# A change to a kernel

A Trainium2 kernel in raw Bass. Each change is traced through the code before it is run; then its result is given, and at the end why.

## The inputs

From the reference program:

~~~python
kernel_name = 'mk_vit_tower_d1_tok_img768_r4_7cfedf'
~~~

The reference program's inputs, by name, type and shape:

~~~text
x: float32 [64, 12, 224, 224]
L0_tok_channel_weights: float32 [12, 192]
L0_attn_w_qkv: float32 [192, 576]
L0_attn_w_proj: float32 [192, 192]
L0_attn_b_proj: float32 [192]
L0_ffn_router_w: float32 [8, 192]
L0_ffn_w1: float32 [8, 192, 768]
L0_ffn_b1: float32 [8, 768]
L0_ffn_w2: float32 [8, 768, 192]
L0_ffn_b2: float32 [8, 192]
~~~

## The kernel

This version passes the check below. Parts that the changes do not touch are left out, as marked.

~~~python
from contextlib import ExitStack
import numpy as np
import concourse.bass as bass
from concourse import mybir
ALU = mybir.AluOpType
ACT = mybir.ActivationFunctionType
F32 = mybir.dt.float32
F32R = mybir.dt.float32r
BF16 = mybir.dt.bfloat16
I32 = mybir.dt.int32
U32 = mybir.dt.uint32
AX = mybir.AxisListType
B, C, IMG, PATCH = 64, 12, 224, 16
G = IMG // PATCH
NTOK = G * G
E = 192
HEADS, HD = 12, 16
NE, FF = 8, 768
EPS = 1e-5
IPS = 4
STEPS = B // IPS
TOK = NTOK // 2
NT = 2 * IPS
EIGHTH = PATCH * PATCH // 8
GROUPS = IPS * C // 16
NSUM = GROUPS * NTOK
U = C + 1
NF = U * (U + 1) // 2
FOFF = [sum(U - a for a in range(i)) for i in range(U)]
HV = HD + 1
NV = HEADS * HV
ATT = E + U
KA = (ATT + 1) // 2
KB = ATT - KA
RES = E + NE
ROW = E + NE + 1
T = 512
TP = T // 128
MC = FF // 128
KH = E // 2
KB1 = E - 128
HF = FF // 2
FB = 5
TOKENS = B * NTOK
CAP = TOKENS + T
IDLE = NE * CAP
CHUNKS = 14
XSLOTS = 7
HALVES = 2
SUMS = NSUM // (CHUNKS * HALVES)
TILES_PER_STEP = 3
PRO = 4
WIDE = 4
MIDDLE = (STEPS - PRO + WIDE) * TILES_PER_STEP
SURE = (STEPS - PRO + 2) * TILES_PER_STEP
TU = TP // 2
TAIL = 3
TILES = MIDDLE + TAIL * TILES_PER_STEP
def halves_left():
    left = (2 * TOKENS - T * SURE + NE * (128 * TU - 1)) // (128 * TU)
    for _ in range(SURE, MIDDLE):
        left = max(left - 2, min(left, NE) - 1)
    return left
for _s in range(PRO, STEPS):
    assert 2 * NTOK * IPS * _s - T * (TILES_PER_STEP * (_s - PRO + 1) + 1) > NE * (T - 1)
assert 2 * NTOK * IPS * (PRO - 1) - T > NE * (T - 1)
assert 2 * TOKENS - T * (SURE - 1) > NE * (T - 1)
assert halves_left() <= TILES - MIDDLE
_C = {}
_W = 0
for _n, _w in (("ident", 128), ("mixinit", 2 * IPS * C), ("spread", IPS * C), ("block", IPS * C),
               ("self", 2 * NF), ("selg", 4 * NF),
               ("e00", U), ("wvinit", NV), ("iota", NE), ("base", NE), ("ids", NT),
               ("tri", 128)):
    _C[_n] = (_W, _w)
    _W += _w
CONSTS = _W
def constants():
    c = np.zeros((128, CONSTS), np.float32)
    def put(name, a, rows):
        o, w = _C[name]
        c[:rows, o:o + w] = np.asarray(a, np.float32).reshape(rows, w)
    put("ident", np.eye(128), 128)
    w = IPS * C
    put("mixinit", np.eye(w, 2 * w), w)
    put("spread", np.tile(np.eye(C), (1, IPS)), C)
    put("block", np.kron(np.eye(IPS), np.ones((C, C))), w)
    first = np.zeros((U, NF))
    second = np.zeros((U, NF))
    once = np.ones(NF)
    for i in range(U):
        for k in range(i, U):
            f = FOFF[i] + k - i
            first[i, f] = second[k, f] = 1
            if i == k:
                once[f] = 0.5
    put("self", np.concatenate([first * once, second], 1), U)
    put("selg", np.concatenate([first * once, second, second * once, first], 1), U)
    e00 = np.zeros((U, U))
    e00[0, 0] = 1
    put("e00", e00, U)
    wv = np.zeros((U, HEADS, HV))
    wv[0, :, HD] = 1
    put("wvinit", wv, U)
    put("iota", np.tile(np.arange(NE), (128, 1)), 128)
    put("base", np.tile(np.arange(NE) * CAP, (128, 1)), 128)
    t = np.arange(NT)
    put("ids", (t % IPS) * NTOK + (t // IPS) * TOK + np.arange(TOK)[:, None], TOK)
    put("tri", np.arange(TOK)[:, None] < np.where(np.arange(128) < TOK, np.arange(128), 0), TOK)
    pad = np.arange(TOKENS, TOKENS + T, dtype=np.int32).reshape(128, TP)
    return c, pad
STEP_ALONE = """S3 P P P P P P P P P P P P P P P P S4 S5 P P S6.0 S6.1 P S6.2 P S6.3 S7.0 P P S7.1 P P S8.0 P S8.1 P S8.2 P P S8.3
    T1 S10 T2 R V.0 V.1 S11 V.2 V.3 S9 Q0 Q1 Q2 Q3""".split()
ORDER = [
    """S1 M2 S2 L J P N0 N1 P N2 X0 M3 W0 X1 S3 P N3 Z0 P S4 P M4 P S5 P M5 W1 P Z1 I B S6.0 Y N4 S6.1 N5""".split(),
    """M0 S6.2 M1 S6.3 P M2 X0 S7.0 N0 S7.1 P N1 M3 S8.0 X1 N2 P S8.1 N3 W0 <F <A P S8.2 M4 Z0 S8.3 P P L B M5 J W1
       S10 R Z1 V.0 V.1 P""".split(),
    """M0 S11 <N4 V.2 <N5 V.3 <Y S9 P M1 P M2 <I W0 N0 X0 P Z0 M3 N1 P N2 P X1 W1 M4 P P L B I P Z1 P M5 P
       <F Q0 H3 Q1 H6 Q2 H8 Q3 H9 <A""".split(),
    """M0 <Y <N3 P <N4 P <N5 <J P M1 H5 <F <A""".split(),
]
LAST = """S3 P P P P P P P P P P S4 S5 P P P G0 S6.0 S6.1 S6.2 S6.3 S7.0 P S7.1 P G4 P P S8.0 S8.1 S8.2 S8.3 S10
    R V.0 V.1 V.2 P V.3 P P P S11 P G2 G1 S9 Q0 P Q1 Q2 Q3 P G3 P P P P""".split()
TAIL_ORDER = [
    """N0 M2 X0 W0 Z0 M3 X1 L B J N1 M4 M5 W1 Z1""".split(),
    """M0 M1 <N2 <Y M2 <N3 <N4 <N5 <I N0 N1 X0 M3 L B X1 N2 J M4 I W0 Z0 W1 Z1 M5 <F <A N3 N4 N5""".split(),
    """M0 <Y <F <A M1 M2 X0 W0 Z0 N0 M3 X1 N1 M4 M5 N2 L B J F A N3 N4 I W1 Z1 N5 Y""".split(),
    """M0 M1""".split(),
]
PARTS = CHUNKS * HALVES
LOW_BY_DVE = (0, 1, 2)
assert STEP_ALONE.count("P") == sum(o.count("P") for o in ORDER) == LAST.count("P") == PARTS
def vit_layer(nc, x, cw, w_qkv, w_proj, b_proj, router, w1, b1, w2, b2, consts, padids, out):
    rows_d = nc.dram_tensor("rows_d", [IDLE + T, ROW], F32, kind="Internal").ap()
    b2_d = nc.dram_tensor("b2_d", [NE, 3, E], BF16, kind="Internal").ap()
    with ExitStack() as ctx:
        def sb(name, shape, dt=F32):
            return ctx.enter_context(nc.sbuf_tensor(name, shape, dt))
        def sem(name):
            return ctx.enter_context(nc.semaphore(name))
        ps = ctx.enter_context(nc.psum_tensor("ps", [128, 8, 512], F32))
        cst = sb("cst", [128, CONSTS])
        tri = sb("tri", [TOK, 128], BF16)
        ones = sb("ones", [128, 128], BF16)
        mix = cst[0:IPS * C, _C["mixinit"][0]:_C["mixinit"][0] + 2 * IPS * C]
        small = sb("small", [C, 4])
        smallr = sb("smallr", [NE, 4])
        resA = sb("resA", [KA, RES])
        resB = sb("resB", [KB, RES])
        score = sb("score", [NF, HEADS, NF])
        b2s = sb("b2s", [NE, 3, E], BF16)
        pad = sb("pad", [128, TP, ROW])
        padi = sb("padi", [128, TP], I32)
        xbuf = sb("xbuf", [128, XSLOTS, HALVES, SUMS, EIGHTH])
        red = sb("red", [128, NSUM])
        mixg = sb("mixg", [128, GROUPS, 2 * IPS * C])
        prod = sb("prod", [TOK, NT, C])
        var1 = sb("var1", [TOK, NT])
        rstd1 = sb("rstd1", [TOK, NT])
        newton = sb("newton", [TOK, 2, NT])
        phi = sb("phi", [TOK, NT, NF])
        gts = sb("gts", [U, IPS, NF])
        phiT = sb("phiT", [NF, NT * TOK])
        gws = sb("gws", [NF, IPS, NV])
        us = sb("us", [NF, HEADS, IPS, HV])
        rden = sb("rden", [TOK, 2, HEADS])
        att = sb("att", [TOK, NT, ATT])
        attA = sb("attA", [KA, NT * TOK])
        attB = sb("attB", [KB, NT * TOK])
        h1s = sb("h1s", [TOK, NT, RES])
        stats = sb("stats", [TOK, NT, 6])
        mv = sb("mv", [TOK, NT, 2])
        var2 = sb("var2", [TOK, NT])
        rstd2 = sb("rstd2", [TOK, NT])
        shift2 = sb("shift2", [TOK, NT])
        top = sb("top", [TOK, NT, NE])
        topi = sb("topi", [TOK, NT, NE], U32)
        gap = sb("gap", [TOK, NT])
        th = sb("th", [TOK, NT])
        idxf = sb("idxf", [TOK, 2, NT])
        hot = sb("hot", [TOK, 2 * NT, NE])
        hotw = sb("hotw", [TOK, 2 * NT, NE])
        gk = sb("gk", [TOK, 2, NT])
        mask = sb("mask", [TOK, (NT + 1) * NE], BF16)
        ids = sb("ids", [TOK, NT])
        base = sb("base", [128, NE])
        sloti = sb("sloti", [TOK, 2 * NT], I32)
        rows = sb("rows", [TOK, NT, ROW])
        endi = sb("endi", [1, NE], I32)
        cons = sb("cons", [128, NE])
        pend = sb("pend", [128, NE])
        pmax = sb("pmax", [128, NE])
        pidx = sb("pidx", [128, NE], U32)
        pick = sb("pick", [128, 8])
        hotE = sb("hotE", [128, 3, NE])
        tmpE = sb("tmpE", [128, NE])
        seli = sb("seli", [1, 3, 2], I32)
        avail = sb("avail", [128, NE])
        xr = sb("xr", [128, 3, TP, ROW])
        w1r = sb("w1r", [128, 3, 2, 2, HF])
        w1h = sb("w1h", [128, 2, FF], F32R)
        w1l = sb("w1l", [128, 2, FF], F32R)
        w2a = sb("w2a", [128, NE, MC, E])
        b1s = sb("b1s", [128, 3, MC])
        b2t = sb("b2t", [128, 3, E], BF16)
        xh = sb("xh", [128, 3, T], F32R)
        xl = sb("xl", [128, 3, T], F32R)
        xb = sb("xb", [128, 3, T], F32R)
        hid = sb("hid", [128, 3, T])
        ridx = sb("ridx", [128, 3, TP], I32)
        gmul = sb("gmul", [128, TP, NE])
        gate = sb("gate", [128, 3, TP])
        ys = sb("ys", [128, 3, TP, E])
        def part_of(t):
            flat = t.rearrange("p a b -> p (a b)") if len(t.shape) == 3 else t.rearrange("p a b c -> p (a b c)")
            used = [0]
            def view(rows, *dims):
                n = int(np.prod(dims))
                used[0] += n
                v = flat[0:rows, used[0] - n:used[0]]
                names = " ".join("abc"[:len(dims)])
                return v.rearrange(f"p ({names}) -> p {names}", **{k: d for k, d in zip("abc", dims)})
            return view
        in_hid, in_xr = part_of(hid[:]), part_of(xr[:])
        repeat = in_hid(IPS * C, IPS * C * 8)
        resT = in_hid(KH, 4, KA)
        qk = in_hid(HD, 2, HEADS, U)
        atmp = in_hid(NF, 2, NF)
        amat = in_hid(U, HEADS, U)
        afac = in_xr(NF, 2, 2 * NF).rearrange("p a (b f) -> p a b f", b=2)
        cws, cwc, rts = in_xr(C, E), in_xr(C, E), in_xr(NE, E)
        b2f = in_xr(NE, 2, E)
        gram, cwT, rtT = in_xr(C, C + IPS * C), in_xr(KH, 2, U), in_xr(KH, 2, NE)
        pos = prod[:].rearrange("p t c -> p (t c)")[:, 0:NT * NE]
        bmat = ys[0:U].rearrange("p a n e -> p (a n e)")[:, 0:HEADS * 2 * NF].rearrange("p (h f) -> p h f", h=HEADS)
        wqkv = w1r[0:KH].rearrange("p b q a f -> p (b q a f)")[:, 0:2 * 3 * E].rearrange("p (a f) -> p a f", a=2)
        def const(name, rows=128):
            o, w = _C[name]
            return cst[0:rows, o:o + w]
        d_cst, d_cw, d_w, d_b2, d_pad = sem("d_cst"), sem("d_cw"), sem("d_w"), sem("d_b2"), sem("d_pad")
        d_x = [sem(f"d_x{i}") for i in range(XSLOTS)]
        d_h1, d_scat, d_add = sem("d_h1"), sem("d_scat"), sem("d_add")
        d_rows = [sem(f"d_rows{i}") for i in range(3)]
        d_w1 = [sem(f"d_w1_{i}") for i in range(3)]
        d_late = [sem(f"d_late{i}") for i in range(3)]
        d_w2 = sem("d_w2")
        SETUP = {
            "pool": ["zeros", "fills", "pad"],
            "dve": ["copies", "cwc", "router", "cwT", "rtT", "gram", "wide", "mix", "mixg", "b2", "amat"]
                   + [f"score{h}" for h in range(HEADS)] + ["score"],
            "act": ["resT", "logits", "values", "qk", "bmat"] + [f"factors{h}" for h in range(HEADS)],
            "pe": ["turned", "gram", "wide", "blocks", "mixg", "turned_res", "logits", "values", "qk", "amat", "bmat"]
                  + [f"factors{h}" for h in range(HEADS)],
        }
        s_set = {e: sem(f"set_{e}") for e in SETUP}
        def given(engine, name, ins):
            ins.then_inc(s_set[engine], 1)
        def set_wait(eng, engine, name):
            eng.wait_ge(s_set[engine], SETUP[engine].index(name) + 1)
        s_dve = sem("dve_step")
        s_dvs = sem("dve_setup")
        s_dvp = sem("dve_pick")
        s_dvg = sem("dve_gate")
        s_pooled = sem("pooled")
        s_mix = sem("mix_ready")
        s_phi = sem("phi_ready")
        s_g, s_phT = sem("moments_ready"), sem("phiT_turned")
        s_gts, s_phTs = sem("moments_copied"), sem("phiT_copied")
        s_gw, s_gws = sem("gw_ready"), sem("gw_copied")
        s_u, s_us = sem("u_ready"), sem("u_copied")
        s_num, s_att = sem("num_ready"), sem("att_ready")
        s_turn, s_tA, s_tB = sem("att_turned"), sem("attT_by_act"), sem("attT_by_dve")
        s_res, s_h1 = sem("residual_ready"), sem("residual_copied")
        s_gap, s_th, s_norm = sem("gap_ready"), sem("tanh_ready"), sem("rows_normalised")
        s_mask, s_rank = sem("mask_ready"), sem("rank_ready")
        s_slots = sem("slots_ready")
        s_pick = sem("tile_picked")
        s_free = sem("adds_landed")
        s_idx = sem("row_numbers_kept")
        s_xt, s_xa, s_xd = sem("rows_turned"), sem("xT_by_act"), sem("xT_by_dve")
        s_w1h, s_w1l = sem("w1_high_ready"), sem("w1_low_ready")
        s_h, s_hT = sem("hidden_ready"), sem("hidden_gelu")
        s_n, s_y, s_ys = sem("chunk_added"), sem("y_ready"), sem("y_scaled")
        s_gate = sem("gate_ready")
        s_avail = sem("lists_counted")
        s_waits = sem("waits_passed")
        s_ends = sem("list_ends_ready")
        NUMB, TURN, RESB = (1, 2, 0, 1), (2, 0, 1, 2), (0, 1, 2, 0)
        USES = ("M0", "M1", "M2", "X0", "M3", "X1", "M4", "M5")
        def bank(b, name):
            return 3 + (len(USES) * b + USES.index(name)) % 3
        in_tail = [False]
        at_end = [False]
        rank_bank, lone = [2], [False]
        def groups(j):
            if isinstance(j, int):
                return TP if j < MIDDLE else TU
            return TU if in_tail[0] else TP
        def ybank(g, b, n):
            return 6 + n // 2 if g == TP else (0, 6, 7)[b % 3]
        def yout(g, b, n):
            return ps[:, ybank(g, b, n), (n % 2) * E:(n % 2 + 1) * E]
        def adds_before(j):
            if groups(j) == TP:
                return j * (16 * TP) + 16 * TP
            return (j - MIDDLE) * (16 * TU) + 16 * TP * (MIDDLE + 1)
        def factors(h):
            return ps[0:NF, 3 + h % FB, 0:4 * NF].rearrange("p (a b f) -> p b a f", a=2, b=2)
        now = [0, -1]
        def loads_to(ahead, each):
            return (now[0] + (now[1] + ahead) // TILES_PER_STEP) * each + each
        wv3 = const("wvinit", U).rearrange("p (h v) -> p h v", h=HEADS)
        outv = out[0:TOKENS].rearrange("(b h p) e -> b p h e", h=2, p=TOK)
        def tiles_do(eng, handlers, s=None, i=None, with_tiles=True, with_step=True, pooling=True, last=False):
            part = 0
            lone[0] = not with_tiles and not last
            rank_bank[0] = 6 if lone[0] else 2
            lists = [LAST if last else STEP_ALONE]
            if with_tiles:
                lists = TAIL_ORDER if at_end[0] else ORDER
            for b, names in enumerate(lists):
                for name in names:
# ... lines 323 to 332 left out
                    elif with_step:
                        stage, quarter = (name.split(".") + [""])[0:2] if name[0] != "Q" else ("Q", name[1:])
                        if stage in handlers:
                            handlers[stage](s, *([int(quarter)] if quarter else []))
# ... lines 337 to 354 left out
        def after_first(s):
            return not isinstance(s, int) or s > 0
        def later(stage):
            return lambda s, *a: stage(s, *a) if after_first(s) else None
        def wait_first(eng, signal, value):
            eng.wait_ge(signal, value)
            eng.sem_inc(s_waits, 1)
        block = ctx.enter_context(nc.Block())
        @block.sync
        def _(sp):
            sp.dma_start(cst[:], consts).then_inc(d_cst, 16)
            def load_chunk(s, k):
                sp.dma_start(xbuf[:, k % XSLOTS].rearrange("p h n w -> p (h n w)"),
                             x[bass.ds(s * (CHUNKS * 128) + k * 128, 128)]).then_inc(d_x[k % XSLOTS], 16)
# ... lines 369 to 394 left out
            def P(s, p):
                k = p // HALVES + XSLOTS
                if p % HALVES == HALVES - 1 and (k < CHUNKS or steps_left[0]):
                    sp.wait_ge(s_pooled, s * PARTS + PARTS + p + 1)
                    load_chunk(s + 1 + k // CHUNKS, k % CHUNKS)
            def load_rows(j, buf, listed, first=False):
                wait_first(sp, s_pick, j + 1)
                row = sp.value_load(seli[0:1, buf, 1:2], min_val=0, max_val=IDLE)
                if not first:
                    wait_first(sp, s_xt, j * 2 - 2)
                    wait_first(sp, s_idx, j - 1)
                wait_first(sp, d_scat, listed * (32 * NT))
                sp.wait_ge(d_h1, listed * 32)
                g = groups(j)
                sp.dma_start(xr[:, buf, 0:g], rows_d[bass.ds(row, 128 * g)]
                             .rearrange("(p n) c -> p n c", n=g)).then_inc(d_rows[buf], 16)
# ... lines 411 to 426 left out
            def B(j, b):
                load_rows(j + 2, (b + 2) % 3, listed[0])
            def J(j, b):
                load_w1(j + 2, (b + 2) % 3)
            def S10(s):
                if isinstance(s, int) and s < PRO - 1:
                    for e in range(s * NE // (PRO - 1), (s + 1) * NE // (PRO - 1)):
                        sp.dma_start(w2a[:, e].rearrange("p m f -> p (m f)"), w2[e]).then_inc(d_w2, 16)
                sp.wait_ge(s_h1, s * IPS + IPS)
                for hf in range(2):
                    sp.dma_start(outv[bass.ds(s * IPS, IPS), :, hf].rearrange("b p e -> p b e"),
                                 h1s[:, hf * IPS:(hf + 1) * IPS, 0:E]).then_inc(d_h1, 16)
            def G4(s):
                for j in range(2):
                    load_rows(j, j, PRO - 1, first=True)
                    load_w1(j, j, first=True)
            handlers = {"P": P, "B": B, "J": J, "S10": S10, "G4": G4}
            for s in range(PRO):
                tiles_do(sp, handlers, s=s, with_tiles=False, last=s == PRO - 1)
# ... lines 446 to 486 left out
            def Q(s, q):
                if q == 0:
                    wait_first(pool, s_norm, s * 4 + 4)
                    wait_first(pool, s_slots, s + 1)
                elif lone[0]:
                    wait_first(pool, (s_gts, s_us, s_tA)[q - 1], (s + 2, s + 2, s * 2 + 3)[q - 1])
                for t in (2 * q, 2 * q + 1):
                    for k in range(2):
                        pool.indirect_dma_start(
                            rows_d, bass.IndirectOffsetOnAxis(ap=sloti[:, k * NT + t:k * NT + t + 1], axis=0),
                            rows[:, t, :], None).then_inc(d_scat, 16)
            def F(j, b):
                pool.wait_ge(d_add, adds_before(j))
                pool.sem_inc(s_free, 1)
            def A(j, b):
                g = groups(j)
                pool.wait_ge(s_idx, j + 1)
                wait_first(pool, s_ys, j * TP + 2 * TP)
                for n in range(g):
                    pool.indirect_dma_start(
                        out, bass.IndirectOffsetOnAxis(ap=ridx[:, b, n:n + 1], axis=0),
                        ys[:, b, n, :], None, compute_op=ALU.add).then_inc(d_add, 16)
            def H(j, b, m):
                if not at_end[0]:
                    wait_first(pool, s_h, j * MC + m + 1)
            def Z(j, b, q):
                if at_end[0] or b in LOW_BY_DVE:
                    return
                nb = (b + 1) % 3
                cols = slice(q * FF // 2, (q + 1) * FF // 2)
                if q == 0 and b - 1 in LOW_BY_DVE:
                    pool.wait_ge(s_w1l, j * 2 + 2)
                pool.wait_ge(s_w1h, j * 2 + 3 + q)
                nc.gpsimd.tensor_tensor(w1l[:, :, cols], w1r[:, nb, q], w1h[:, :, cols].bitcast(F32),
                                        ALU.subtract).then_inc(s_w1l, 1)
            def G0(s):
                wait_first(pool, d_pad, 32)
                for n in range(TP):
                    pool.indirect_dma_start(
                        out, bass.IndirectOffsetOnAxis(ap=padi[:, n:n + 1], axis=0),
                        pad[:, n, 0:E], None, compute_op=ALU.add).then_inc(d_add, 16)
            def G1(s):
                Z(-1, -1, 0)
                Z(-1, -1, 1)
            schedule(pool, {"Q": Q, "H": H, "F": F, "A": A, "Z": Z, "G0": G0, "G1": G1})
        @block.scalar
        def _(act):
# ... lines 534 to 546 left out
            given("act", "qk", copy(qk[:].rearrange("p a h u -> p (a h u)"), ps[0:HD, 5, 0:2 * HEADS * U]))
            def S3(s):
                act.wait_ge(s_g, s + 1)
                copy(gts[:].rearrange("p i f -> p (i f)"), ps[0:U, 0, 0:IPS * NF]).then_inc(s_gts, 1)
                act.wait_ge(s_phT, s + 1)
                copy(phiT[:].rearrange("p (a b) -> p a b", a=2), ps[0:NF, 1:3, 0:IPS * TOK]).then_inc(s_phTs, 1)
            def S4(s):
                act.wait_ge(s_gw, s + 1)
                copy(gws[:].rearrange("p (a b) v -> p a (b v)", a=2), ps[0:NF, 0:2, 0:2 * NV]).then_inc(s_gws, 1)
            def S5(s):
                act.wait_ge(s_u, s + 1)
                hh = HEADS // 2
                w = hh * IPS * HV
                copy(us[:, 0:hh].rearrange("p h i v -> p (h i v)"), ps[0:NF, 2, 0:w])
                copy(us[:, hh:HEADS].rearrange("p h i v -> p (h i v)"), ps[0:NF, 0, 0:w]).then_inc(s_us, 1)
            def S7(s, g):
                act.wait_ge(s_turn, s * 4 + 2 * g + 1)
                copy(attA[:, g * IPS * TOK:(g + 1) * IPS * TOK],
                     ps[0:KA, TURN[2 * g], 0:IPS * TOK]).then_inc(s_tA, 1)
            def S8(s, q):
                if q == 0:
                    if after_first(s):
                        act.wait_ge(d_h1, s * 32)
                act.wait_ge(s_res, s * 4 + q + 1)
                copy(h1s[:, 2 * q:2 * q + 2, :],
                     ps[0:TOK, RESB[q], 0:2 * RES].rearrange("p (a r) -> p a r", a=2)).then_inc(s_h1, 1)
            def V(s, q):
                if q == 0:
                    act.wait_ge(s_gap, s + 1)
                    nc.scalar.activation(th[:], gap[:], ACT.Tanh, scale=0.5).then_inc(s_th, 1)
                    if after_first(s):
                        act.wait_ge(d_scat, s * (32 * NT))
                for t in (2 * q, 2 * q + 1):
                    last = nc.scalar.activation(rows[:, t, 0:E], h1s[:, t, 0:E], ACT.Identity,
                                                bias=shift2[:, t:t + 1], scale=rstd2[:, t:t + 1])
                last.then_inc(s_norm, 1)
            def M(j, b, m):
                act.wait_ge(s_h, j * MC + m + 1)
                act.wait_ge(s_n, j * MC + m + 1)
                if m == 0:
                    act.wait_ge(d_late[b % 3], loads_to(0, 48))
                g = groups(j)
                nc.scalar.activation(hid[:, m % 3, 0:128 * g], ps[:, bank(b, f"M{m}"), 0:128 * g], ACT.Gelu,
                                     bias=b1s[:, b, m:m + 1]).then_inc(s_hT, 1)
            def W(j, b, q, first=False):
                nb = (b + 1) % 3
                cols = slice(q * FF // 2, (q + 1) * FF // 2)
                if not first:
                    act.wait_ge(s_h, j * MC + 3 * q + 3)
                if q == 0:
                    act.wait_ge(d_w1[nb], loads_to(1, 16))
                else:
                    act.wait_ge(d_late[nb], loads_to(1, 48))
                copy(w1h[:, :, cols], w1r[:, nb, q]).then_inc(s_w1h, 1)
            def X(j, b, q):
                nb = (b + 1) % 3
                g = groups(j + 1)
                act.wait_ge(s_xt, j * 2 + q + 3)
                if q == 0:
                    copy(xh[:, nb, 0:128 * g], ps[:, bank(b, "X0"), 0:128 * g]).then_inc(s_xa, 1)
                else:
                    copy(xb[KB1:128, nb, 0:128 * g], ps[KB1:128, bank(b, "X1"), 0:128 * g]).then_inc(s_xa, 1)
            def Y(j, b):
                act.wait_ge(s_gate, j + 1)
                act.wait_ge(s_free, j + 1)
                g = groups(j)
                for i in range(g):
                    if i == 0 and g == TP:
                        act.wait_ge(s_y, j + 1)
                    elif i == g - 2:
                        act.wait_ge(s_n, j * MC + MC + 3)
                    nc.scalar.activation(ys[:, b, i, :], yout(g, b, i), ACT.Copy,
                                         scale=gate[:, b, i:i + 1]).then_inc(s_ys, TP // g)
            def G1(s):
                now[:] = [0, -1]
                W(-1, -1, 0, first=True)
                W(-1, -1, 1, first=True)
            def G2(s):
                now[:] = [0, -1]
                X(-1, -1, 0)
                X(-1, -1, 1)
            def G3(s):
                now[:] = [0, 0]
                M(0, 0, 0)
                M(0, 0, 1)
            set_wait(act, "pe", "bmat")
            given("act", "bmat", copy(bmat.rearrange("p (a b) f -> p a (b f)", b=2), ps[0:U, 0:6, 0:4 * NF]))
            for h in range(HEADS):
# ... lines 635 to 638 left out
                if h == 1:
                    S3(0)
                elif h == 7:
                    S4(0)
            schedule(act, {"S3": later(S3), "S4": later(S4), "S5": S5, "S7": S7, "S8": S8, "V": V, "M": M, "W": W,
                           "X": X, "Y": Y, "G1": G1, "G2": G2, "G3": G3})
        @block.tensor
        def _(pe):
# ... lines 647 to 649 left out
            def turn(dst, src):
                n = src.shape[0]
                return nc.tensor.transpose(dst, src, ident[0:n, 0:n])
# ... lines 653 to 700 left out
            given("pe", "amat", last)
            def S1(s):
                pe.wait_ge(s_pooled, s * PARTS + PARTS)
                for hf in range(2):
                    for g in range(GROUPS):
                        o = g * NTOK + hf * TOK
                        last = mm(ps[0:TOK, 1, hf * 96:(hf + 1) * 96], red[:, o:o + TOK], mixg[:, g],
                                  start=g == 0, stop=g == GROUPS - 1)
                last.then_inc(s_mix, 1)
            def S3(s):
                pe.wait_ge(s_phi, s + 1)
                for i in range(IPS):
                    for hf in range(2):
                        t = hf * IPS + i
                        last = mm(ps[0:U, 0, i * NF:(i + 1) * NF], phi[:, t, 0:U], phi[:, t, :],
                                  start=hf == 0, stop=hf == 1)
                last.then_inc(s_g, 1)
                for t in range(NT):
                    last = turn(ps[0:NF, 1 + t // IPS, (t % IPS) * TOK:(t % IPS + 1) * TOK], phi[:, t, :])
                last.then_inc(s_phT, 1)
            def S4(s):
                pe.wait_ge(s_gts, s + 1)
                pe.wait_ge(s_phTs, s + 1)
                for i in range(IPS):
                    last = mm(ps[0:NF, i // 2, (i % 2) * NV:(i % 2 + 1) * NV], gts[:, i, :],
                              const("wvinit", U), start=True, stop=True)
                last.then_inc(s_gw, 1)
            def S5(s):
                pe.wait_ge(s_gws, s + 1)
                for h in range(HEADS):
                    w = IPS * HV
                    bank, o = (2, h) if h < HEADS // 2 else (0, h - HEADS // 2)
                    last = mm(ps[0:NF, bank, o * w:(o + 1) * w].rearrange("p (i v) -> p i v", i=IPS),
                              score[:, h, :], gws[:, :, h * HV:(h + 1) * HV], start=True, stop=True)
                last.then_inc(s_u, 1)
            def S6(s, q):
                if q == 0:
                    pe.wait_ge(s_us, s + 1)
                elif q == 3:
                    pe.wait_ge(s_att, s * 4 + 1)
                for t in (2 * q, 2 * q + 1):
                    last = mm(ps[0:TOK, NUMB[q], (t % 2) * NV:(t % 2 + 1) * NV],
                              phiT[:, t * TOK:(t + 1) * TOK], us[:, :, t % IPS, :], start=True, stop=True)
                    if t % 2:
                        last.then_inc(s_num, 1)
            def S7(s, g):
                for c in range(2):
                    k, w, o = 2 * g + c, (KA, KB)[c], (0, KA)[c]
                    pe.wait_ge(s_att, s * 4 + (2, 3, 4, 4)[k])
                    if k == 3:
                        pe.wait_ge(s_tA, s * 2 + 1)
                    for i in range(IPS):
                        last = turn(ps[0:w, TURN[k], i * TOK:(i + 1) * TOK], att[:, g * IPS + i, o:o + w])
                    last.then_inc(s_turn, 1)
            def S8(s, q):
                pe.wait_ge(s_tA, s * 2 + (1, 2, 2, 2)[q])
                pe.wait_ge(s_tB, s * 2 + (1, 1, 2, 2)[q])
                if q == 3:
                    pe.wait_ge(s_h1, s * 4 + 1)
                for t in (2 * q, 2 * q + 1):
                    o = ps[0:TOK, RESB[q], (t % 2) * RES:(t % 2 + 1) * RES]
                    mm(o, attA[:, t * TOK:(t + 1) * TOK], resA[:], start=True, stop=False)
                    last = mm(o, attB[:, t * TOK:(t + 1) * TOK], resB[:], start=False, stop=True)
                last.then_inc(s_res, 1)
            def S9(s):
                pe.wait_ge(s_mask, s + 1)
                w = (NT + 1) * NE
                mm(ps[:, rank_bank[0], 0:w], tri[:], mask[:], start=True, stop=False)
                for k in range(1, NT + 1):
                    last = mm(ps[:, rank_bank[0], k * NE:w], ones[0:TOK], mask[:, 0:w - k * NE], start=False, stop=k == NT)
                last.then_inc(s_rank, 1)
# ... lines 772 to 788 left out
            def X(j, b, q, first=False):
                nb = (b + 1) % 3
                if q == 0:
                    pe.wait_ge(d_rows[nb], loads_to(1, 16))
                if not first:
                    pe.wait_ge(s_hT, j * MC + (3, 5)[q])
                for n in range(groups(j + 1)):
                    last = turn(ps[:, bank(b, f"X{q}"), n * 128:(n + 1) * 128], xr[:, nb, n, q * KB1:q * KB1 + 128])
                last.then_inc(s_xt, 1)
# ... lines 798 to 817 left out
            def G2(s):
                now[:] = [0, -1]
                X(-1, -1, 0, first=True)
                X(-1, -1, 1, first=True)
            def G3(s):
                pe.wait_ge(d_w2, 16 * NE)
                now[:] = [0, 0]
                M(0, 0, 0)
                M(0, 0, 1)
# ... lines 827 to 832 left out
            set_wait(pe, "dve", "mixg")
            S1(0)
            selg = const("selg", U)
            for h in range(HEADS):
# ... lines 837 to 842 left out
                if h == 4:
                    S3(0)
                elif h == 9:
                    S4(0)
            set_wait(pe, "dve", "score")
            def T1(s):
                pe.wait_ge(s_h1, s * 4 + 2)
                S1(s + 1)
            schedule(pe, {"S1": S1, "T1": T1, "S3": later(S3), "S4": later(S4), "S5": S5, "S6": S6, "S7": S7, "S8": S8,
                          "S9": S9, "M": M, "X": X, "N": N, "G2": G2, "G3": G3})
        @block.vector
        def _(dve):
            V = nc.vector
# ... lines 856 to 858 left out
            def mark(ins, kind="step"):
                pos_[kind] += 1
                return ins.then_inc(own_sem[kind], 1)
            def own(i, kind="step", alone=False):
                wait = wait_first if alone else type(dve).wait_ge
                wait(dve, own_sem[kind], i * links[kind] + pos_[kind])
            def bc(ap, n):
                return ap.unsqueeze(len(ap.shape)).to_broadcast(list(ap.shape) + [n])
            def P(s, p, first=False):
                k, h = p // HALVES, p % HALVES
                if p == 0 and not first:
                    dve.wait_ge(s_mix, s + 1)
                if h == 0:
                    dve.wait_ge(d_x[k % XSLOTS], (s + 1) * (16 * CHUNKS // XSLOTS) + 16 * (k // XSLOTS) + 16)
                V.tensor_reduce(red[:, p * SUMS:(p + 1) * SUMS], xbuf[:, k % XSLOTS, h], AX.X,
                                ALU.add).then_inc(s_pooled, 1)
            n_set = [0]
            n_early = [0]
            def link(ins):
                n_set[0] += 1
                ins.then_inc(s_dvs, 1)
                dve.wait_ge(s_dvs, n_set[0])
            pooled = iter(range(PARTS))
            def pool_first(n):
                for _ in range(n):
                    P(-1, next(pooled), first=True)
# ... lines 885 to 921 left out
            def inverse_root(s, y, v):
                mark(V.tensor_scalar(y.bitcast(I32), v.bitcast(I32), -0.5, float(0x5f3759df), ALU.mult, ALU.add))
                own(s)
                for _ in range(3):
                    mark(V.tensor_tensor(newton[:, 0], y, y, ALU.mult))
                    own(s)
                    mark(V.scalar_tensor_tensor(out=newton[:, 1], in0=newton[:, 0], scalar=-0.5, in1=v,
                                                op0=ALU.mult, op1=ALU.mult))
                    own(s)
                    mark(V.scalar_tensor_tensor(out=y, in0=newton[:, 1], scalar=1.5, in1=y,
                                                op0=ALU.add, op1=ALU.mult))
                    own(s)
            att_ch = att[:, :, E:E + C]
            def S2(s, round=None):
                if round is None:
                    round = s
# ... lines 938 to 957 left out
            def T2(s):
                before = pos_["step"]
                S2(s + 1, s)
                ahead.append(pos_["step"] - before)
            def S6(s, q):
                dve.wait_ge(s_num, s * 4 + q + 1)
                num = ps[0:TOK, NUMB[q], 0:2 * NV].rearrange("p (a h v) -> p a h v", a=2, h=HEADS)
                if q:
                    dve.wait_ge(s_att, s * 4 + q)
                mark(V.reciprocal(rden[:].unsqueeze(3), num[:, :, :, HD:HV]))
                own(s)
                V.tensor_tensor(att[:, 2 * q:2 * q + 2, 0:E].rearrange("p a (h d) -> p a h d", h=HEADS),
                                num[:, :, :, 0:HD], bc(rden[:], HD), ALU.mult).then_inc(s_att, 1)
            def S7(s, g):
                dve.wait_ge(s_turn, s * 4 + 2 * g + 2)
                V.tensor_copy(attB[:, g * IPS * TOK:(g + 1) * IPS * TOK],
                              ps[0:KB, TURN[2 * g + 1], 0:IPS * TOK]).then_inc(s_tB, 1)
            def S8(s, q):
                dve.wait_ge(s_h1, s * 4 + q + 1)
                for t in (2 * q, 2 * q + 1):
                    V.bn_stats(stats[:, t, :], h1s[:, t, 0:E])
                    last = V.max(top[:, t, :], h1s[:, t, E:RES])
                mark(last)
            def S10(s):
                own(s, alone=True)
                for t in range(NT):
# ... lines 984 to 996 left out
            def R(s):
                inverse_root(s, rstd2[:], var2[:])
                V.scalar_tensor_tensor(out=shift2[:].unsqueeze(2), in0=mv[:, :, 0:1], scalar=-1.0,
                                       in1=rstd2[:].unsqueeze(2), op0=ALU.mult, op1=ALU.mult)
                V.tensor_tensor(gap[:], gap[:], rstd2[:], ALU.mult).then_inc(s_gap, 1)
            def S11(s):
                if after_first(s):
                    dve.wait_ge(d_scat, s * (32 * NT))
# ... lines 1005 to 1013 left out
                mark(V.tensor_tensor(rows[:, :, E:E + NE], hotw[:, 0:NT, :], hotw[:, NT:2 * NT, :], ALU.add))
            def S9(s):
                dve.wait_ge(s_rank, s + 1)
                own(s)
# ... lines 1018 to 1033 left out
            def count_rows(n):
                V.tensor_copy(avail[:], base[:]).then_inc(s_avail, 1)
                wait_first(dve, s_avail, n)
            primed = []
            def S1(s):
                pos_["step"] = 0
                if primed:
                    count_rows(s - PRO + 2)
# ... lines 1042 to 1044 left out
                def then(ins, alone=False):
                    mark(ins, "pick")
                    own(j + 2, "pick", alone)
# ... lines 1048 to 1063 left out
            def X(j, b, q, first=False):
                nb = (b + 1) % 3
                g = groups(j + 1)
                if q == 0:
                    dve.wait_ge(s_xa, j * 2 + 3)
                    V.tensor_tensor(xl[:, nb, 0:128 * g], ps[:, bank(b, "X0"), 0:128 * g],
                                    xh[:, nb, 0:128 * g].bitcast(F32), ALU.subtract).then_inc(s_xd, 1)
                    dve.wait_ge(d_rows[nb], loads_to(1, 16))
# ... lines 1072 to 1078 left out
                else:
                    dve.wait_ge(s_xa, j * 2 + 4)
                    V.tensor_tensor(xb[0:KB1, nb, 0:128 * g], ps[KB1:128, bank(b, "X1"), 0:128 * g],
                                    xb[KB1:128, nb, 0:128 * g].bitcast(F32), ALU.subtract).then_inc(s_xd, 1)
            def Z(j, b, q):
                if not at_end[0] and b not in LOW_BY_DVE:
                    return
                nb = (b + 1) % 3
                cols = slice(q * FF // 2, (q + 1) * FF // 2)
                if q == 0:
                    dve.wait_ge(s_w1l, j * 2 + 2)
                dve.wait_ge(s_w1h, j * 2 + 3 + q)
                V.tensor_tensor(w1l[:, :, cols], w1r[:, nb, q], w1h[:, :, cols].bitcast(F32),
                                ALU.subtract).then_inc(s_w1l, 1)
            def I(j, b):
                nb = (b + 1) % 3
                dve.wait_ge(s_free, j + 2)
                g = groups(j + 1)
                V.tensor_reduce(ridx[:, nb, 0:g], xr[:, nb, 0:g, ROW - 1:ROW].bitcast(I32), AX.X,
                                ALU.max).then_inc(s_idx, 1)
            def G0(s):
                count_rows(1)
                L(-2, -2)
                L(-1, -1)
            def G2(s):
                now[:] = [0, -1]
                primed.append(True)
                X(-1, -1, 0, first=True)
                X(-1, -1, 1)
                I(-1, -1)
            def list_ends():
                V.tensor_copy(endi[:], base[0:1, :]).then_inc(s_ends, 1)
                count_rows(STEPS - PRO + 2)
# ... lines 1112 to 1117 left out
            pool_first(PARTS - 12)
            S2(0)
            for h in range(HEADS):
                if h in (2, 4, 6, 8, 10):
# ... lines 1122 to 1131 left out
            def P_left(s, p):
                if after_first(s) or p >= n_early[0]:
                    P(s, p)
            schedule(dve, {"P": P_left, "S1": S1, "S2": S2, "T2": T2, "S6": S6, "S7": S7, "S8": S8, "S10": S10, "R": R,
                           "S11": S11, "S9": S9, "L": L, "X": X, "I": I, "Z": Z, "G0": G0, "G2": G2},
                     before_tail=list_ends)
    return nc
_INS = ["x", "L0_tok_channel_weights", "L0_attn_w_qkv", "L0_attn_w_proj", "L0_attn_b_proj", "L0_ffn_router_w",
        "L0_ffn_w1", "L0_ffn_b1", "L0_ffn_w2", "L0_ffn_b2"]
def kernel(**inputs):
# ... lines 1142 to 1145 left out
    def give(name, a):
        arrays[name] = np.ascontiguousarray(a)
        args.append(nc.dram_tensor(name, arrays[name].shape, mybir.dt.from_np(arrays[name].dtype),
                                   kind="ExternalInput").ap())
# ... lines 1150 to 1164 left out
    args.append(nc.dram_tensor("result", (TOKENS + T, E), F32, kind="ExternalOutput").ap())
# ... lines 1166 to 1169 left out
~~~

## The check

Each version is built for the chip and then run in the instruction-level simulator with its race detector on. The run must end, and the outputs must be finite and agree with the reference within bounds. A version can fail by a data race, a semaphore race, a deadlock, NaN or inf, wrong values, a read of memory that it has not written, or a refusal by the build. The simulator fills memory that was never written with NaN and refuses most reads of bytes that still belong to an earlier tile. The race detector takes semaphore waits and drains, with what follows from them, as order. Queue order serves between TensorE's matmuls and transposes, except in the row-tile case below; on another engine it does not order a compute instruction's write after an earlier compute instruction's read, whatever the distance. It also counts as data races, when nothing orders them, two engines on one PSUM bank and 32-partition quadrant, reads included; two matmuls from different row tiles of one tiling mode into one bank and quadrant; and two Pool instructions in which different Q7 cores both read or both write the same 16 partitions, the cores being counted from each operand's start partition. A wait on an engine's compute instruction covers its earlier compute instructions. Most reads of SBUF or PSUM bytes last written under another tensor's name are refused, padding included.

## Change 1, to the kernel above

~~~diff
--- before.py
+++ after.py
@@ -112,12 +112,11 @@
 STEP_ALONE = """S3 P P P P P P P P P P P P P P P P S4 S5 P P S6.0 S6.1 P S6.2 P S6.3 S7.0 P P S7.1 P P S8.0 P S8.1 P S8.2 P P S8.3
     T1 S10 T2 R V.0 V.1 S11 V.2 V.3 S9 Q0 Q1 Q2 Q3""".split()
 ORDER = [
-    """S1 M2 S2 L J P N0 N1 P N2 X0 M3 W0 X1 S3 P N3 Z0 P S4 P M4 P S5 P M5 W1 P Z1 I B S6.0 Y N4 S6.1 N5""".split(),
-    """M0 S6.2 M1 S6.3 P M2 X0 S7.0 N0 S7.1 P N1 M3 S8.0 X1 N2 P S8.1 N3 W0 <F <A P S8.2 M4 Z0 S8.3 P P L B M5 J W1
-       S10 R Z1 V.0 V.1 P""".split(),
-    """M0 S11 <N4 V.2 <N5 V.3 <Y S9 P M1 P M2 <I W0 N0 X0 P Z0 M3 N1 P N2 P X1 W1 M4 P P L B I P Z1 P M5 P
-       <F Q0 H3 Q1 H6 Q2 H8 Q3 H9 <A""".split(),
-    """M0 <Y <N3 P <N4 P <N5 <J P M1 H5 <F <A""".split(),
+    """S1 M2 S2 P P L J P N0 N1 N2 X0 M3 W0 X1 S3 N3 P Z0 P P S4 P M4 M5 W1 P P Z1 P P P I B Y N4 S5 N5""".split(),
+    """M0 M1 M2 X0 S6.0 P S6.1 N0 N1 S6.2 P M3 X1 N2 P N3 W0 P S6.3 S7.0 <F <A S7.1 Z0 P P S8.0 L B M4 M5 J S8.1 P P W1 P Z1 P""".split(),
+    """M0 S8.2 S8.3 S10 R <F <A P <N4 <N5 <Y M1 M2 <I W0 V.0 S11 N0 P X0 Z0 M3 V.1 N1 V.2 N2 P X1 S9 V.3 W1 M4 Q0 H6 Q1 H8 Q2
+       I P L B H9 Q3 Z1 P P M5""".split(),
+    """M0 <Y <N3 <N4 <N5 <J M1 H11 <F <A""".split(),
 ]
 LAST = """S3 P P P P P P P P P P S4 S5 P P P G0 S6.0 S6.1 S6.2 S6.3 S7.0 P S7.1 P G4 P P S8.0 S8.1 S8.2 S8.3 S10
     R V.0 V.1 V.2 P V.3 P P P S11 P G2 G1 S9 Q0 P Q1 Q2 Q3 P G3 P P P P""".split()
~~~

### Trace

1. Hunk by hunk; the single hunk replaces the four `ORDER` lists.
 - List 0: `P` becomes 12, `S5` moves after `Y N4`, and `S6.0`, `S6.1` leave.
 - List 1: takes `S6.0` to `S8.1`; `S8.2`, `S8.3`, `S10`, `R`, `V.0`, `V.1` leave.
 - List 2: takes those, puts `<F <A` before the Q stages, drops `H3`, and keeps `H6`, `H8`, `H9`.
 - List 3: loses its `P` entries, and `H5` becomes `H11` before `<F <A`.
 - Touched: PSUM banks 0 to 7, `s_h`, `s_free`, `s_idx`, `s_ys`, `s_att`. No shapes change.

2. Does the builder's assert hold? `P` counts are 12 in list 0, 10 in list 1, 6 in list 2 and 0 in list 3. The sum is 28 = `PARTS` = 14*2. No refusal there.

3. Can the late `S5` form a cycle with `Y`? ScalarE runs Y, then S5. Y waits `s_n >= j*MC+MC+3`, the tile's last N. TensorE runs N4, S5, N5, and its S5 waits only for `s_gws` from the earlier S4. N5 is reached without ScalarE's S5, so that edge closes. `S6.0` then waits for `s_us`.

4. Do the low banks stay ordered? S6 uses banks 1, 2, 0, 1, and its fourth write waits for `s_att >= s*4+1`. S8 uses 0, 1, 2, 0, and its q=3 waits for `s_h1 >= s*4+1`. S9 writes bank 2 after `s_mask`; VectorE's S8.2 waited for ScalarE's copy from bank 2 earlier in its queue. The next S1 writes bank 1 after all 28 pools of the step, and the last pools follow VectorE's S8.3. These places close on waits.

5. Are hid slots free? M(m) waits `s_n >= j*MC+m+1`, an offset of three, so it needs N(m-3). In list 2, M0(2) needs N3(1) from list 1; `<N4 <N5` precede M1 and M2. In list 3, TensorE gives N3(2) right after M0(3). No cycle.

6. Pool in list 2: F(1), A(1), then Q0. A(1) waits for the scaled rows of tile 1. ScalarE reaches `<Y` after M0(2), S8.2 and S8.3, none of which needs Q. V.0 comes later on ScalarE. This reorder closes.

7. What does `s_free` mean? F(j) waits `d_add >= adds_before(j)` = 64j+64: the pad adds plus those of tiles up to j-1. Y(j) waits for j+1 and reuses a three-deep `ys`, so the adds of j-3 must have landed, which F(j-2) attests. I(j) waits for j+2 and reuses `ridx` from tile j-2, which F(j-1) attests. Both fit a count primed with two; the priming is left out, and any smaller one makes the waits stricter. Hence I(3) needs F(2).

8. Where is F(2)? In list 3, on Pool, after `H11`. H is `wait_first(pool, s_h, j * MC + m + 1)`. A name without `<` belongs to the list's own tile, as `M0` there is tile 3; the branch choosing j is left out. The earlier `H5` gives 3*6+6 = 24, M5(3), which list 0 issues before I(3). `H11` gives 3*6+12 = 30, M5(4), a matmul of list 1 of the next step.

9. Can TensorE reach M5(4) without F(2)? VectorE in list 0 runs Z1, the pools, then I(3), and stops at `dve.wait_ge(s_free, j + 2)`, value 5. Its S6 and X(4) follow. TensorE in list 1 issues M0, M1, M2, X0 and S6.0 to S6.2, and S6.3 then waits for `s_att`, incremented only by VectorE's S6. M4 and M5 stand behind it. In the bank rotation M4 also takes the bank that held X0, which VectorE's `xl` subtraction must read first. So `s_h` stays below 30.

10. The cycle is Pool H11 -> TensorE M5(4) -> VectorE S6 -> VectorE I(3) -> Pool F(2) -> Pool H11. Could another agent raise `s_free`? Besides the priming, the printed code has only F's `pool.sem_inc(s_free, 1)`. If the left-out branch gave H the preceding tile, the target would be 24 and the cycle would vanish; that is the remaining doubt.

11. Other H waits: H6, H8, H9 with j=2 want 19, 21, 22, namely M0, M2, M3 of tile 3. Those need Y(2), which asks for F(0), already passed. They close.

12. Weighing: the P count, banks, hid slots and the moved scatter close on printed waits. The list 3 wait is met at the first middle step, on every schedule, under the natural reading of the names. The forecast is engines waiting on each other for ever.

Verdict before the run: it deadlocks (chance of passing: 36 in 100).

### Result

The version deadlocked.

~~~text
DeadlockException: Deadlock detected!
simulate(): machine quiescent with 15 timeline(s) still parked — deadlock:
  Core 0: PE waits for DVE, DVE waits for PL, PL waits for PE.
  The program has branches, so an instruction said to be still to come may never run.
  Core 0: PE is stuck at I-5057 (Matmult, kernel.py:741): att_ready (Sem145) is 20 and must be >= 21. DVE I-8980 (TensorTensor, kernel.py:968) adds 1 on each pass of its loop, and DVE is stuck in that loop at I-8957; 7 more instructions would add to it.
  Core 0: DVE is stuck at I-8957 (TensorReduce, kernel.py:1096): adds_landed (Sem158) is 4 and must be >= 5. PL I-2374 (EventSemaphore) adds 1 on each pass of its loop, and PL is stuck in that loop at I-2502; 20 more instructions would add to it.
  Core 0: PL is stuck at I-2502 (EventSemaphore, just after kernel.py:494): hidden_ready (Sem165) is 28 and must be >= 30. PE I-4741 (Matmult, kernel.py:786) adds 1 on each pass of its loop, and PE is stuck in that loop at I-5057; 125 more instructions would add to it.
  Core 0: ACT is stuck at I-3229 (TensorCopy, kernel.py:563): att_turned (Sem146) is 20 and must 
~~~

## Trying a fix

Steps 8 to 10 found it: Pool's `H11` wants 30 while `hidden_ready` is 28, PE lacks `att_ready` 21, and DVE lacks `adds_landed` 5, which `<F` supplies. Pacing at `H5` needs 24, before that loop; `H6`, `H8` and `H9` want at most 22 and stay.

~~~diff
--- before.py
+++ after.py
@@ -117,5 +117,5 @@
     """M0 S8.2 S8.3 S10 R <F <A P <N4 <N5 <Y M1 M2 <I W0 V.0 S11 N0 P X0 Z0 M3 V.1 N1 V.2 N2 P X1 S9 V.3 W1 M4 Q0 H6 Q1 H8 Q2
        I P L B H9 Q3 Z1 P P M5""".split(),
-    """M0 <Y <N3 <N4 <N5 <J M1 H11 <F <A""".split(),
+    """M0 <Y <N3 <N4 <N5 <J M1 H5 <F <A""".split(),
 ]
 LAST = """S3 P P P P P P P P P P S4 S5 P P P G0 S6.0 S6.1 S6.2 S6.3 S7.0 P S7.1 P G4 P P S8.0 S8.1 S8.2 S8.3 S10
~~~

M5(3) raises `s_h` to 24 in list 0 and is issued before any TensorE stage that needs I(3), so F(2) can run and I(3) gets its 5. The moved stages and the early scatter are kept. The risk is a second fault in the reordered lists, above all a semaphore race on `d_scat`; V.0 and S11 wait for the earlier scatters before Q0, which speaks against one. Chance of passing: 82 in 100.

The patched version passed the check.

The run confirms that the patched version passes the check; it was not run on a chip. The patch cures the fault: Pool reaches F(2) without a TensorE stage that waits for I(3), and no check is loosened. It gives up only the later pacing point of the last list; the moved stages and the earlier Q stages stay. No part of the reordering was tested alone. On the printed waits, putting `<F` ahead of `H11` would also break this cycle, since F(2) waits only for adds of tiles up to 1; that was not run.

## Why change 1 failed

A pacing wait must ask for a count that its supplier can reach without anything queued behind that wait. This follows from the code's own waits and increments. Before the change `H5` kept to it: M5 of the list's own tile is issued before TensorE reaches a stage that needs the next I. A chip would hang too: the Trainium skill's page on debugging hangs names an unsatisfiable set of semaphore waits as a cause of hangs.

The trace in hindsight. Steps 8 to 10 decided it. Step 9 is incomplete: its list "M0, M1, M2, X0 and S6.0 to S6.2" skips M3, which stands before S6.3. Recounted, `s_h` is 24+4 = 28 there, not 27; it still stays below 30. Step 11 is false where "Those need Y(2)" covers M0 of tile 3: `M0` stands ahead of `<Y` in the last list, and TensorE, which issues it, has no Y of its own. No printed line shows that M2 of tile 3 needs Y(2) either; its own waits are left out. The step's finding that these H waits close still holds. Steps 7, 8 and 10 rested partly on left-out priming or the tile-choosing branch. The message settles the priming of `s_free` at two (4 after F(0) and F(1)) and H's j at 3; the patched version's pass fits both.

To carry over. When an ordering list moves a pacing wait, compute the count it asks for, find the instruction that supplies it, and check that none of that instruction's predecessors needs something queued behind the wait.
